# A change to a kernel

A Trainium2 kernel in raw Bass. Each change is traced through the code before it is run; then its result is given, and at the end why.

## The inputs

From the reference program:

~~~python
kernel_name = 'mk_prb_d1_jaxref_r8_dca872'
_drawn_inputs = setup_inputs
def setup_inputs(seed: int=0):
    np.random.seed(seed)
    _w = jnp.asarray
    def _L0_attn_setup():
        import jax, jax.numpy as jnp
        import numpy as np
        EMB = 128
        HEADS = 16
        HEAD_SIZE = EMB // HEADS
        B, T = (2, 256)
        key = jax.random.key(seed)
        k1, k2, k3 = jax.random.split(key, 3)
        x = jax.random.normal(k1, (B, T, EMB), dtype=jnp.float32)
        w_qkv = jax.random.normal(k2, (EMB, 3 * EMB), dtype=jnp.float32) * EMB ** (-0.5)
        w_proj = jax.random.normal(k3, (EMB, EMB), dtype=jnp.float32) * EMB ** (-0.5)
        b_proj = jnp.zeros((EMB,), dtype=jnp.float32)
        return {'x': x, 'w_qkv': w_qkv, 'w_proj': w_proj, 'b_proj': b_proj}
    _L0_attn_in = _L0_attn_setup()
    def _L0_ffn_setup():
        import jax, jax.numpy as jnp
        import numpy as np
        HIDDEN = 128
        INTER = 512
        N_EXPERTS = 8
        TOP_K = 2
        INIT_STD = 0.02
        key = jax.random.key(seed)
        ks = jax.random.split(key, 6)
        x = jax.random.normal(ks[0], (2, 128, HIDDEN), dtype=jnp.float32)
        Wg = jax.random.normal(ks[1], (N_EXPERTS, HIDDEN), dtype=jnp.float32) * INIT_STD
        W1 = jax.random.normal(ks[2], (N_EXPERTS, HIDDEN, INTER), dtype=jnp.float32) * INIT_STD
        b1 = jnp.zeros((N_EXPERTS, INTER), dtype=jnp.float32)
        W2 = jax.random.normal(ks[3], (N_EXPERTS, INTER, HIDDEN), dtype=jnp.float32) * INIT_STD
        b2 = jnp.zeros((N_EXPERTS, HIDDEN), dtype=jnp.float32)
        return {'x': x, 'Wg': Wg, 'W1': W1, 'b1': b1, 'W2': W2, 'b2': b2}
    _L0_ffn_in = _L0_ffn_setup()
    _d = {'L0_attn_x': _L0_attn_in['x'], 'L0_attn_w_qkv': _L0_attn_in['w_qkv'], 'L0_attn_w_proj': _L0_attn_in['w_proj'], 'L0_attn_b_proj': _L0_attn_in['b_proj'], 'L0_ffn_Wg': _L0_ffn_in['Wg'], 'L0_ffn_W1': _L0_ffn_in['W1'], 'L0_ffn_b1': _L0_ffn_in['b1'], 'L0_ffn_W2': _L0_ffn_in['W2'], 'L0_ffn_b2': _L0_ffn_in['b2']}
    _x0 = _d['L0_attn_x']
    _d['L0_attn_x'] = jax.random.normal(jax.random.fold_in(jax.random.key(seed), 1), (4, 1024, 128), dtype=_x0.dtype)
    del _x0
    return _d
def setup_inputs(seed=0):
    import zlib
    import numpy as np
    out = dict(_drawn_inputs(seed))
    spreads = {'L0_attn_b_proj': (0.0, 0.1), 'L0_ffn_b1': (0.0, 0.483), 'L0_ffn_b2': (0.0, 0.1)}
    factors = {}
    for name, (base, spread) in spreads.items():
        noise = np.random.default_rng([zlib.crc32(name.encode()), seed]).standard_normal(out[name].shape)
        drawn = base * np.exp(spread * noise) if base else spread * noise
        out[name] = jnp.asarray(drawn.astype(out[name].dtype))
    for name, factor in factors.items():
        out[name] = (out[name] * factor).astype(out[name].dtype)
    return out
~~~

## The kernel

This version passes the check below. Parts that the changes do not touch are left out, as marked.

~~~python
from contextlib import ExitStack
import concourse.bass as bass
import numpy as np
from concourse import mybir
F32 = mybir.dt.float32
F32R = mybir.dt.float32r
I32 = mybir.dt.int32
ACT = mybir.ActivationFunctionType
ALU = mybir.AluOpType
AX = mybir.AxisListType
B, T, C = 4, 1024, 128
TOK = B * T
P = 128
NT = TOK // P
TPB = T // P
H, D = 16, 8
HG = 4
G4 = H // HG
UNITS = B * G4
E, I = 8, 512
CH = I // P
W = 512
EPS = 1e-5
SCALE = float(D) ** -0.5
LOW = -3.0e38
MASKED = -1.0e30
BK = 256
TOPK = 2
NBLK = (TOPK * TOK - E) // BK + E
GB = 4
SLOTS = NBLK * BK
XW = C + 1
SPARE = 6
BACK = TOPK * TOK + SPARE * P
THR = TOK // BK
VD = D + 1
VPAD = 32
K_ID, K_MASK, K_U, K_ONE = 0, P, 2 * P, 3 * P
K_RANK = 4 * P
K_THR = K_RANK + E
K_LOWER = K_THR + THR
K_BLK = K_LOWER + E * E
K_DEST = K_BLK + NBLK
CONSTS = K_DEST + TOPK * NT + SPARE
SUB = [(0, j, P * j, W - P * j) for j in range(4)] + [(1, j, W, W) for j in range(4)] + \
      [(1, j, P * j, T - P * j) for j in range(4, TPB)]
NS = len(SUB)
DIAG = [s for s, (c, j, q, n) in enumerate(SUB) if q == P * j]
MAXES = [(i, 0, P * (i + 1), True, 0) for i in range(4)] + \
        [x for i in range(4, TPB) for x in ((i, 0, W, False, 1), (i, W, P * (i + 1) - W, True, 0))]
NM = HG * len(MAXES)
HALF_M = HG * 4
FFN_UNIT = list(range(3, UNITS - 1))
GROUP_OF = {u: f for f, u in enumerate(FFN_UNIT)}
NGRP = len(FFN_UNIT)
FIRST = [NBLK * f // NGRP for f in range(NGRP + 1)]
VG_TILES = [list(range(t, min(t + 3, NT))) for t in range(0, NT, 3)]
def blocks_of(f):
    return range(FIRST[f], FIRST[f + 1])
def uses(f, i):
    return sum(FIRST[g + 1] - FIRST[g] > i for g in range(f + 1))
def user_before(f, i):
    for g in range(f - 1, -1, -1):
        if FIRST[g + 1] - FIRST[g] > i:
            return g, FIRST[g] + i
    return None
def sent(lane, f):
    return len(range(lane, BK // P * FIRST[f], SPARE))
def half_of(f, i):
    return [b for b in blocks_of(f) if (b - FIRST[f]) // 2 == i]
def setup_parts():
    parts = [("weights",), ("stats", 0), ("stats", 1), ("norm", 0), ("xt", 0), ("xt", 1)]
    parts += [("qk", 0, j, c) for c in range(2) for j in range(2)]
    parts += [("relay", n) for n in range(2)] + [("clear",), ("fetch",), ("relay", 2)]
    parts += [("norm", 1), ("xt", 2), ("stats", 2), ("xt", 3), ("vg", 0), ("norm", 2), ("stats", 3), ("xt", 4), ("vg", 1),
              ("xt", 5), ("vg", 2), ("norm", 3), ("xt", 6), ("vg", 3), ("xt", 7)]
    maxima = [("max", 0, m) for m in range(HALF_M)]
    for r in range(4, len(VG_TILES)):
        parts += maxima[2 * r - 8:2 * r - 6] + [("vg", r)]
    parts += [("top_two",)] + maxima[14:] + [("negate", 0, 0), ("prefix",), ("rows", 0, 0), ("slots",)]
    parts += [("w1", e) for e in range(E)] + [("scatter", t, 0) for t in range(4)]
    return parts
def row_phase(n, s, maxima):
    low, high = [x for x in maxima if x[2] % HG < 2], [x for x in maxima if x[2] % HG >= 2]
    first = [(low, 1), (high, 0)] if len(low) >= len(high) else [(high, 0), (low, 1)]
    parts = []
    for beside, half in first:
        parts += beside[:1] + [("scores", n, s, half)] + beside[1:]
    return parts
def unit_parts(n):
    parts, f, nf = [], GROUP_OF.get(n), GROUP_OF.get(n + 1)
    ahead = [("max", n + 1, m) for m in range(NM)] if n + 1 < UNITS else []
    if n == 0:
        ahead = [("max", 0, m) for m in range(HALF_M, NM)] + ahead
    todo = list(ahead)
    def take(count):
        group, todo[:] = todo[:count], todo[count:]
        return group
    def after_maxima(group):
        out = []
        for x in group:
            if x[2] == HALF_M - 1 or x[2] == NM - 1:
                out.append(("negate", x[1], int(x[2] == NM - 1)))
        return out
    def late_values():
        if n > 0:
            parts.extend([("values", n - 1, NS - 1), ("evacuate", n - 1, 1)])
    if n >= 1 and n + 2 < UNITS:
        parts.append(("relay", n + 2))
    if f is not None:
        for b in blocks_of(f):
            parts.append(("hidden", f, b))
            if b - FIRST[f] == 1:
                late_values()
            group = take(12 // len(blocks_of(f)))
            parts.extend(group + after_maxima(group))
        if f + 1 < NGRP:
            parts.append(("load_up", f + 1))
    subs = [(b, u) for b in blocks_of(f) for u in range(BK // P)] if f is not None else []
    full_array = ("rows_in", "turn", "columns", "project", "qk", "down", "hidden")
    step_of = (2, 3, 4, 5, 7, 8) if len(subs) == 6 else range(2, 2 + len(subs))
    here = 0
    for s in range(NS):
        count = -(-len(todo) // (NS - s))
        if n == 0:
            count = 8 if s < 4 else 6
        group = take(count)
        if not any(x[0] in full_array for x in parts[here:]):
            parts.append(("warm", n, s))
        here = len(parts)
        parts.extend(row_phase(n, s, group[:4]))
        parts.extend(group[4:] + after_maxima(group))
        if s == 0 and f is None:
            late_values()
        if s > 0:
            parts.append(("values", n, s - 1))
        if s == 0 and n > 0:
            parts.append(("rows", n, 1))
        if s == 3 and n == 0:
            parts.append(("rows", 0, 1))
        if s == 7 and n + 1 < UNITS:
            parts.append(("rows", n + 1, 0))
        if s == 1 and n > 0:
            parts.append(("turn", n - 1, 1))
        if subs and s - 1 in step_of:
            parts.append(("send", f) + subs[step_of.index(s - 1)])
        if subs and s in step_of:
            parts.append(("down", f) + subs[step_of.index(s)])
        if s == 4:
            parts.append(("evacuate", n, 0))
        if s == 3 and n % G4 == 0 and n > 0:
            parts.append(("columns", n // G4 - 1, 1))
        if s == 6:
            parts.append(("turn", n, 0))
        if s in (5, 7) and (n == 6 or (n % G4 == 0 and n > G4)):
            parts.append(("project", 0 if n == 6 else n // G4 - 1, s // 2 - 2))
        if s in (2, 3, 4, 5) and n % G4 == 1 and n // G4 + 1 < B:
            parts.append(("qk", n // G4 + 1, s % 2, s // 2 - 1))
        if s == 8 and n % G4 == G4 - 1:
            parts.append(("columns", n // G4, 0))
        if s == 11 and n == UNITS - 1:
            parts.append(("project", B - 1, 0))
        if s == 9 and f is not None and f + 1 < NGRP:
            parts.append(("load_down", f + 1))
        if nf is not None and s == 7:
            parts.append(("load_rows", nf))
            if nf == 0:
                parts.extend([("reload",), ("load_up", 0), ("load_down", 0)])
        if nf is not None and s in (10, 11):
            parts.append(("rows_in", nf, s - 10))
        if n < 2:
            i = 4 + 30 * n + (5 * s + 1) // 2
            for x in range(i, 4 + 30 * n + (5 * s + 6) // 2):
                parts.append(("scatter", x, 0))
        if n == UNITS - 1 and s == 0:
            parts.extend(("fetch_back", b) for b in range(B))
        if n == UNITS - 1 and s in (4, 6, 8, 10):
            b = (4, 6, 8, 10).index(s)
            parts.append(("combine", b))
            if b < B - 1:
                parts.append(("store", b))
    return parts
def schedule():
    parts = setup_parts()
    for n in range(UNITS):
        parts += unit_parts(n)
    n = UNITS - 1
    parts += [("values", n, NS - 1), ("evacuate", n, 1), ("turn", n, 1),
              ("columns", B - 1, 1), ("project", B - 1, 1), ("store", B - 1)]
    scatters = iter([(t, k) for k in range(TOPK) for t in range(NT)])
    return [("scatter",) + next(scatters) if x[0] == "scatter" else x for x in parts]
SCHED = schedule()
FREES = {"xt": "D", "qk": "D", "vg": "A", "max": "D", "prefix": "D", "rows": "A", "turn": "D", "columns": "A",
         "project": "D", "rows_in": "D", "down": "D"}
AUX = [x for x in SCHED if x[0] in FREES]
AUXI = {x: i for i, x in enumerate(AUX)}
NEXT_AUX = {x: next((y for y in SCHED[i:] if y[0] in FREES), None) for i, x in enumerate(SCHED) if x[0] == "warm"}
WARM = 3
D_AFTER = {x: sum(FREES[y[0]] == "D" for y in AUX[:i + 1]) for i, x in enumerate(AUX)}
A_AFTER = {x: sum(FREES[y[0]] == "A" for y in AUX[:i + 1]) for i, x in enumerate(AUX)}
PAIRS = [x for x in SCHED if x[0] in ("scores", "hidden")]
PAIRI = {x: i for i, x in enumerate(PAIRS)}
HIGH = {x: i for i, x in enumerate(x for x in SCHED if x[0] in ("xt", "qk", "rows_in"))}
NORMS = {x: i for i, x in enumerate(x for x in SCHED if x[0] == "norm")}
STATS = {x: i for i, x in enumerate(x for x in SCHED if x[0] == "stats")}
XT = {x: i for i, x in enumerate(x for x in SCHED if x[0] == "xt")}
VALS = {x: i for i, x in enumerate(x for x in SCHED if x[0] == "values")}
EVAC = {x: i for i, x in enumerate(x for x in SCHED if x[0] == "evacuate")}
SELS = {x: i for i, x in enumerate(x for x in SCHED if x[0] == "scores" and x[2] in DIAG)}
TURNS = {x: i for i, x in enumerate(x for x in SCHED if x[0] == "turn")}
PROJ = {x: i for i, x in enumerate(x for x in SCHED if x[0] == "project")}
ROWS = {x: i for i, x in enumerate(x for x in SCHED if x[0] == "rows")}
RELAYS = [x for x in SCHED if x[0] == "relay"]
LAST_MAX = {(n, c): max(D_AFTER["max", n, m] for m in (range(HALF_M) if c == 0 else range(HALF_M, NM)))
            for n in range(UNITS) for c in range(2)}
def both(table, n, s):
    return max(table["scores", n, s, half] for half in range(2)) + 1
def wait(eng, sem, value):
    if value > 0:
        eng.wait_ge(sem, value)
def bcast(ap, n):
    return ap.unsqueeze(len(ap.shape)).to_broadcast([*ap.shape, n])
def mid(ap, n):
    return ap.unsqueeze(1).to_broadcast([ap.shape[0], n, ap.shape[1]])
def layer_kernel(nc, x, w_qkv, w_proj, b_proj, Wg, W1, b1, W2, b2, consts, out):
    ctx = ExitStack()
    with ctx:
        def sb(name, shape, dt=F32):
            return ctx.enter_context(nc.sbuf_tensor(name, shape, dt))
        def sem(name):
            return ctx.enter_context(nc.semaphore(name))
        cst = sb("cst", [P, CONSTS])
        ident, cmask = cst[:, K_ID:K_ID + P], cst[:, K_MASK:K_MASK + P]
        upper, ones = cst[:, K_U:K_U + P], cst[:, K_ONE:K_ONE + P]
        rank8, thr = cst[:, K_RANK:K_RANK + E], cst[:, K_THR:K_THR + THR]
        lower8 = cst[:, K_LOWER:K_LOWER + E * E].rearrange("p (a b) -> p a b", b=E)
        blk_no = cst[0:1, K_BLK:K_BLK + NBLK]
        dest = [cst[:, K_DEST + NT * k:K_DEST + NT * k + NT] for k in range(TOPK)]
        spare = cst[:, K_DEST + TOPK * NT:K_DEST + TOPK * NT + SPARE]
        wall = sb("wall", [P, 3 * C + E])
        wh, wl = sb("wh", [P, 3 * C + E], F32R), sb("wl", [P, 3 * C + E], F32R)
        wp, bp = sb("wp", [P, C]), sb("bp", [P, C])
        small, smallT = sb("small", [P, P]), sb("smallT", [P, 72])
        b1T, wgT = smallT[:, 0:32], smallT[:, 64:72]
        xrow = sb("xrow", [P, NT, XW])
        xn = xrow[:, :, 0:C]
        xh, xl = sb("xh", [P, TOK], F32R), sb("xl", [P, TOK], F32R)
        stats = sb("stats", [P, NT, 6])
        meanvar, rstd, veps, half_ = sb("meanvar", [P, NT, 2]), sb("rstd", [P, NT]), sb("veps", [P, NT]), sb("half", [P, E])
        kqh, kql = sb("kqh", [P, 2, T], F32R), sb("kql", [P, 2, T], F32R)
        kT = [sb(f"kT{i}", [P, T], F32R) for i in range(3)]
        qT = [sb(f"qT{i}", [P, T], F32R) for i in range(3)]
        zero = sb("zero", [P, C])
        v = sb("v", [P, NT * H * VD + VPAD])
        probs = sb("probs", [P, 2, HG, W])
        maxes, mrow = sb("maxes", [P, TPB, 3, HG]), sb("mrow", [P, 4, HG])
        mneg, mT = sb("mneg", [P, HG, D, 4]), sb("mT", [P, P])
        junk = sb("junk", [P, 3, P])
        ot, rden = sb("ot", [P, 2, W]), sb("rden", [P, 4, HG])
        attn, attnT = sb("attn", [P, TPB, G4, HG, D]), sb("attnT", [P, T])
        hid = sb("hid", [P, GB, CH, BK])
        w1b = [sb(f"w1b{i}", [P, 2, I], F32R) for i in range(GB)]
        w2b = [sb(f"w2b{i}", [P, CH, C]) for i in range(GB)]
        bias = [sb(f"bias{i}", [P, CH + C]) for i in range(GB)]
        xsin, back = sb("xsin", [P, 2 * GB, XW]), sb("back", [P, 2, 2 * GB], I32)
        xsh, xsl = sb("xsh", [P, GB * BK], F32R), sb("xsl", [P, GB * BK], F32R)
# ... lines 267 to 275 left out
        def gtile(i):
            return tmp[:, i * NT * E:(i + 1) * NT * E].rearrange("p (t e) -> p t e", e=E)
# ... lines 278 to 287 left out
        sc = [ctx.enter_context(nc.psum_tensor(f"sc{i}", [P, 2, W], F32)) for i in range(2)]
        aux = [ctx.enter_context(nc.psum_tensor(f"aux{i}", [P, W], F32)) for i in range(3)]
        ov = ctx.enter_context(nc.psum_tensor("ov", [P, W], F32))
        w1_scr = nc.dram_tensor("w1_scr", [E, P, 2 * I], F32, kind="Internal").ap()
        b_scr = nc.dram_tensor("b_scr", [E, P, CH + C], F32, kind="Internal").ap()
        xs = nc.dram_tensor("xs", [SLOTS, XW], F32, kind="Internal").ap()
        ys = nc.dram_tensor("ys", [BACK, C], F32, kind="Internal").ap()
# ... lines 295 to 314 left out
        dest_set, back_ready, returned = sem("dest_set"), sem("back_ready"), [sem(f"returned{i}") for i in range(SPARE)]
        comb1_done, comb2_done, stored = sem("comb1_done"), sem("comb2_done"), sem("stored")
        block = ctx.enter_context(nc.Block())
        def bank(part):
            return aux[AUXI[part] % 3]
        def pair(part):
            return sc[PAIRI[part] % 2]
        @block.sync
        def _(sp):
# ... lines 324 to 336 left out
            for part in SCHED:
                what = part[0]
                if what == "relay":
# ... lines 340 to 343 left out
                    else:
                        sp.wait_ge(sc_ready, both(PAIRI, n - 3, NS - 1))
                    if n % G4 == 0:
                        sp.wait_ge(aux_d, D_AFTER["qk", n // G4, 1, 1])
# ... lines 348 to 365 left out
                elif what == "w1":
                    e = part[1]
                    sp.wait_ge(w1l_done, e + 1)
                    sp.dma_start(w1_scr[e], w1b[e % GB][:, :, :].bitcast(F32).rearrange("p a i -> p (a i)")) \
                        .then_inc(w1_stored, 16)
                elif what == "reload":
                    sp.wait_ge(scattered, 16 * TOPK * NT)
                    for b in range(B):
                        sp.dma_start(res[:, TPB * b:TPB * b + TPB, :], x_v[:, b]).then_inc(reloaded[b], 16)
                elif what == "load_rows":
                    f = part[1]
                    if f == 0:
                        sp.wait_ge(scattered, 16 * TOPK * NT)
                    else:
                        sp.wait_ge(aux_ready, AUXI["rows_in", f - 1, 1] + 1)
                        sp.wait_ge(back_ready, f)
                    sp.dma_start(xsin[:, 0:2 * len(blocks_of(f)), :],
                                 xs[BK * FIRST[f]:BK * FIRST[f + 1]].rearrange("(t p) c -> p t c", p=P)) \
                        .then_inc(rows_loaded, 16)
                elif what == "load_up":
                    f = part[1]
                    if f == 0:
                        sp.wait_ge(slots_ready, 1)
                        sp.wait_ge(w1_stored, 16 * E)
                    for i, b in enumerate(blocks_of(f)):
                        if user_before(f, i):
                            sp.wait_ge(sc_ready, PAIRI[("hidden",) + user_before(f, i)] + 1)
                        experts[b] = sp.value_load(eb[0:1, b:b + 1], min_val=0, max_val=E - 1)
                        sp.dma_start(w1b[i][:, :, :].bitcast(F32).rearrange("p a i -> p (a i)"),
                                     w1_scr[bass.ds(experts[b], 1)].rearrange("o p f -> p (o f)")) \
                            .then_inc(up_loaded[i], 16)
                elif what == "load_down":
                    f = part[1]
                    if f == 0:
                        sp.wait_ge(b_stored, 32)
                    for i, b in enumerate(blocks_of(f)):
                        if user_before(f, i):
                            sp.wait_ge(aux_d, D_AFTER[("down",) + user_before(f, i) + (1,)])
                        sp.dma_start(w2b[i][:, :, :], W2[bass.ds(experts[b], 1)].rearrange("o (c p) h -> p (o c) h", p=P)) \
                            .then_inc(down_loaded[i], 16)
                        sp.dma_start(bias[i][:, :], b_scr[bass.ds(experts[b], 1)].rearrange("o p f -> p (o f)")) \
                            .then_inc(down_loaded[i], 16)
                elif what == "fetch_back":
                    b = part[1]
                    for lane in range(SPARE):
                        sp.wait_ge(returned[lane], 16 * sent(lane, NGRP))
                    sp.wait_ge(aux_ready, AUXI["qk", B - 1, 1, 1] + 1)
                    rows = ys[TOPK * T * b:TOPK * T * (b + 1)].rearrange("(t p k) c -> k p t c", p=P, k=TOPK)
                    for k in range(TOPK):
                        sp.dma_start(yg[k][:, TPB * b:TPB * b + TPB, :], rows[k]).then_inc(gathered[b], 16)
                elif what == "store":
                    b = part[1]
                    if b < B - 1:
                        sp.wait_ge(comb2_done, b + 1)
                    else:
                        sp.wait_ge(aux_d, D_AFTER["project", b, 1])
                    sp.dma_start(out_v[:, b], res[:, TPB * b:TPB * b + TPB, :]).then_inc(stored, 16)
            sp.wait_ge(stored, 16 * B)
        @block.gpsimd
        def _(pool):
            nc.gpsimd.memset(small[:, :], 0.0).then_inc(small_zero, 1)
            nc.gpsimd.memset(half_[:, :], -0.5).then_inc(pchain, 1)
            nc.gpsimd.memset(zrow[:, :, 0:C], 0.0)
            nc.gpsimd.memset(zero[:, :], 0.0).then_inc(zeroed, 1)
            for i in range(3):
                nc.gpsimd.memset(kT[i][:, :].bitcast(F32), 1.0).then_inc(zeroed, 1)
            chains = 1
            pool.wait_ge(c_loaded, 16)
            nc.gpsimd.tensor_copy(zrow[:, :, C], spare).then_inc(dest_set, 1)
            nc.gpsimd.tensor_copy(xrow[:, :, C], dest[0]).then_inc(dest_set, 1)
            for part in SCHED:
                what = part[0]
                if what == "stats":
                    i = part[1]
                    t = slice(TPB * i, TPB * i + TPB)
                    pool.wait_ge(mv_ready, i + 1)
                    nc.gpsimd.tensor_scalar(veps[:, t], meanvar[:, t, 1], EPS, None, ALU.add).then_inc(pchain, 1)
                    chains += 1
                    pool.wait_ge(pchain, chains)
                    nc.gpsimd.tensor_tensor(rstd[:, t], veps[:, t], half_[:, :], ALU.pow).then_inc(rstd_ready, 1)
                    if i == 1:
                        for k in range(3):
                            nc.gpsimd.memset(qT[k][:, :].bitcast(F32), 0.0).then_inc(zeroed, 1)
                        nc.gpsimd.memset(mneg[:, :, :, :], 0.0).then_inc(zeroed, 1)
                        nc.gpsimd.memset(v[:, :], 1.0).then_inc(zeroed, 1)
                elif what == "weights":
                    pool.wait_ge(wh_done, 1)
                    nc.gpsimd.tensor_tensor(wl[:, :], wall[:, :], wh[:, :].bitcast(F32), ALU.subtract).then_inc(wl_done, 1)
                elif what == "w1":
                    e = part[1]
                    pool.wait_ge(w1h_done, e + 1)
                    nc.gpsimd.tensor_tensor(w1b[e % GB][:, 1, :], w1_in[:, e, :], w1b[e % GB][:, 0, :].bitcast(F32),
                                            ALU.subtract).then_inc(w1l_done, 1)
                elif what == "scatter":
                    t, k = part[1:]
                    if (t, k) == (0, 0):
                        pool.wait_ge(slots_ready, 1)
                        pool.wait_ge(xn_ready, 2 * B)
                        pool.wait_ge(xs_zero, 16 * SPARE)
                    if (t, k) == (0, 1):
                        pool.wait_ge(scattered, 16 * NT)
                        nc.gpsimd.tensor_copy(xrow[:, :, C], dest[1]).then_inc(dest_set, 1)
                        pool.wait_ge(dest_set, 3)
                    nc.gpsimd.indirect_dma_start(
                        out=xs[:, :], out_offset=bass.IndirectOffsetOnAxis(ap=posi[:, k, t:t + 1], axis=0),
                        in_=xrow[:, t, :], in_offset=None).then_inc(scattered, 16)
                elif what == "scores" and part[2] in DIAG:
                    s, half = part[2:]
                    pool.wait_ge(sc_done, PAIRI[part] + 1)
# ... lines 475 to 477 left out
                elif what == "load_up":
                    f = part[1]
                    if f <= B:
                        b = f - 1
                        if b >= 0:
# ... lines 483 to 485 left out
                            for c in range(2):
                                dst = res[:, TPB * b + 4 * c:TPB * b + 4 * c + 4, :]
                                nc.gpsimd.tensor_tensor(dst, dst, mid(bp[:, :], 4), ALU.add).then_inc(based, 1)
                elif what == "rows_in" and part[2] == 1:
                    f = part[1]
                    subs = BK // P * len(blocks_of(f))
# ... lines 492 to 504 left out
        def _(act):
# ... lines 506 to 508 left out
            act.dma_start(small[64:72, :], Wg).then_inc(s_loaded, 16)
            for part in SCHED:
                what = part[0]
                if what == "weights":
# ... lines 513 to 544 left out
                elif what == "rows":
                    act.wait_ge(aux_ready, AUXI[part] + 1)
                    i = ROWS[part]
                    for c in range(2):
                        before = sum(1 for x, k in ROWS.items() if k < i and x[2] == c)
                        wait(act, rows_set[c], 16 * before)
                    nc.scalar.copy(mT[:, :].bitcast(F32R), bank(part)[:, 0:P]).then_inc(aux_a, 1)
                elif what == "scores":
# ... lines 553 to 557 left out
                    if s >= 2:
                        act.wait_ge(pv_done, VALS["values", n, s - 2] + 1)
                    elif n > 0:
                        act.wait_ge(pv_done, VALS["values", n - 1, NS - 2 + s] + 1)
                    nc.scalar.activation(probs[:, s % 2, 2 * half:2 * half + 2, 0:cols], pair(part)[:, :, 0:cols],
                                         ACT.Exp).then_inc(sc_done, 1)
                elif what == "hidden":
# ... lines 565 to 576 left out
                    last_.then_inc(sc_done, 1)
                elif what == "evacuate":
                    n, c = part[1:]
                    act.wait_ge(pv_done, VALS["values", n, 3 if c == 0 else NS - 1] + 1)
                    if ("turn", n - 1, c) in TURNS:
                        act.wait_ge(aux_ready, AUXI["turn", n - 1, c] + 1)
                    nc.scalar.copy(ot[:, c, :], ov[:, :]).then_inc(ot_evac, 1)
                elif what == "rows_in":
# ... lines 585 to 595 left out
        def _(pe):
            def aux_free(part):
                i = AUXI[part] - 3
                if i >= 0:
                    if FREES[AUX[i][0]] == "D":
                        pe.wait_ge(aux_d, D_AFTER[AUX[i]])
                    else:
                        pe.wait_ge(aux_a, A_AFTER[AUX[i]])
            def split_product(out_, wh_, wl_, mh, ml):
                nc.tensor.matmul(out_, wh_, mh, start=True, stop=False)
                nc.tensor.matmul(out_, wh_, ml, start=False, stop=False)
                return nc.tensor.matmul(out_, wl_, mh, start=False, stop=True)
            def split_tokens(dst, tok):
                nc.tensor.matmul(dst, xh[:, tok], wh[:, 2 * C:3 * C + E], start=True, stop=False)
                nc.tensor.matmul(dst, xh[:, tok], wl[:, 2 * C:3 * C + E], start=False, stop=False)
                return nc.tensor.matmul(dst, xl[:, tok], wh[:, 2 * C:3 * C + E], start=False, stop=True)
            pe.wait_ge(c_loaded, 16)
            pe.wait_ge(s_loaded, 32)
            nc.tensor.transpose(ov[:, 0:P], small[:, :], ident).then_inc(smallT_ready, 1)
            for part in SCHED:
                what = part[0]
                if what in FREES:
# ... lines 618 to 632 left out
                elif what == "vg":
                    for i, t in enumerate(VG_TILES[part[1]]):
                        tok = slice(P * t, P * t + P)
                        dst = bank(part)[:, (C + E) * i:(C + E) * (i + 1)]
# ... lines 637 to 657 left out
                elif what == "scores":
# ... lines 659 to 667 left out
                    last_.then_inc(sc_ready, 1)
                elif what == "values":
                    n, s = part[1:]
                    c, j, q, cols = SUB[s]
                    if j == 0 and ("evacuate", n - 1 + c, 1 - c) in EVAC:
                        pe.wait_ge(ot_evac, EVAC["evacuate", n - 1 + c, 1 - c] + 1)
                    if s in DIAG:
                        pe.wait_ge(sel_done, both(SELS, n, s))
# ... lines 676 to 683 left out
                elif what == "warm":
                    unit = NEXT_AUX[part]
                    if unit:
                        aux_free(unit)
                        for _ in range(WARM):
                            nc.tensor.matmul(bank(unit)[:, 0:P], ident, upper, start=True, stop=True)
                elif what == "turn":
                    n, c = part[1:]
                    pe.wait_ge(ot_evac, EVAC["evacuate", n, c] + 1)
                    for t in range(4):
                        last_ = nc.tensor.transpose(bank(part)[:, P * t:P * t + P], ot[:, c, P * t:P * t + P], ident)
                    last_.then_inc(aux_ready, 1)
                elif what == "columns":
                    b, c = part[1:]
                    pe.wait_ge(aux_d, D_AFTER["turn", G4 * b + G4 - 1, c])
                    for t in range(4):
                        last_ = nc.tensor.transpose(bank(part)[:, P * t:P * t + P],
# ... lines 701 to 740 left out
        def _(dve):
            links = [0]
            def link(ins):
                links[0] += 1
                ins.then_inc(chain, 1)
                dve.wait_ge(chain, links[0])
            def one_hot(dst, values_, top, rank):
                link(nc.vector.reduce_max(top, values_, axis=AX.X))
                link(nc.vector.tensor_tensor(eq, values_, bcast(top, E), ALU.is_equal))
                link(nc.vector.tensor_tensor(eq, eq, mid(rank8, NT), ALU.mult))
                link(nc.vector.reduce_max(rank, eq, axis=AX.X))
                link(nc.vector.tensor_tensor(dst, eq, bcast(rank, E), ALU.is_equal))
            def top_two():
                dve.wait_ge(aux_a, A_AFTER["vg", len(VG_TILES) - 1])
                nc.vector.memset(scan[0], 0.0)
                link(nc.vector.memset(scan[1], 0.0))
                one_hot(first1, logits, top1, c1)
                link(nc.vector.scalar_tensor_tensor(out=rest, in0=first1, scalar=LOW, in1=logits,
                                                    op0=ALU.mult, op1=ALU.add))
                one_hot(first2, rest, top2, c2)
                nc.vector.tensor_tensor(dlt, top2, top1, ALU.subtract).then_inc(dlt_ready, 1)
                sel = scan[0][:, 17:17 + NT, :]
                link(nc.vector.tensor_tensor(sel, first1, first2, ALU.add))
                nc.vector.reduce_sum(cnt8, sel.rearrange("p t e -> p e t"), axis=AX.X).then_inc(cnt_ready, 1)
            def slots():
                dve.wait_ge(aux_d, D_AFTER["prefix",])
                pre, tot = cnts[:, 0:E], cnts[:, E:2 * E]
                link(nc.vector.tensor_tensor(nbc, bcast(tot, THR), mid(thr, E), ALU.is_gt))
# ... lines 769 to 773 left out
                link(nc.vector.tensor_tensor(cuminc, cumex, nb, ALU.add))
                for i, d in enumerate((1, 2, 4, 8, 16)):
                    src, dst = scan[i % 2], scan[1 - i % 2]
                    link(nc.vector.tensor_tensor(dst[:, 16:16 + NT, :], src[:, 16:16 + NT, :],
                                                 src[:, 16 - d:16 - d + NT, :], ALU.add))
                link(nc.vector.tensor_tensor(slotv, scan[1][:, 16:16 + NT, :], mid(basep, NT), ALU.add))
                for k, first in enumerate((first1, first2)):
                    link(nc.vector.tensor_tensor(eq, first, slotv, ALU.mult))
                    link(nc.vector.reduce_sum(pos, eq, axis=AX.X))
# ... lines 783 to 787 left out
                link(nc.vector.tensor_copy(eb[:, :], ebf))
                dve.wait_ge(ex_ready, 1)
                link(nc.vector.tensor_scalar(den, ex, 1.0, None, ALU.add))
                link(nc.vector.reciprocal(r12[:, 0, :], den))
                nc.vector.tensor_tensor(r12[:, 1, :], ex, r12[:, 0, :], ALU.mult).then_inc(slots_ready, 1)
            def low_part(part, dst, high, cols):
                dve.wait_ge(high_done, HIGH[part] + 1)
                nc.vector.tensor_tensor(dst, bank(part)[:, 0:cols], high.bitcast(F32), ALU.subtract).then_inc(aux_d, 1)
            def negated_maxima(n, c):
                i = 2 * n + c
                dve.wait_ge(aux_d, LAST_MAX[n, c])
                wait(dve, aux_ready, AUXI["rows", n, 0] + 1 if c else (AUXI["rows", n - 1, 1] + 1 if n else 0))
                nc.vector.reduce_max(mrow[:, :, :], maxes[:, 4 * c:4 * c + 4].rearrange("p t s h -> p t h s"),
                                     axis=AX.X).then_inc(mrow_done, 1)
                dve.wait_ge(mrow_done, i + 1)
                hi = mneg[:, :, 0, :].rearrange("p h t -> p t h")
                lo = mneg[:, :, 1, :].rearrange("p h t -> p t h")
                nc.vector.tensor_scalar(hi.bitcast(F32R), mrow[:, :, :], -1.0, None, ALU.mult).then_inc(negh_done, 1)
                dve.wait_ge(negh_done, i + 1)
                nc.vector.scalar_tensor_tensor(out=lo.bitcast(F32R), in0=mrow[:, :, :], scalar=-1.0, in1=hi,
                                               op0=ALU.mult, op1=ALU.subtract).then_inc(mneg_ready, 1)
            nc.vector.memset(maxes[:, :, :, :], LOW)
            for part in SCHED:
                what = part[0]
                if what == "stats":
                    i = part[1]
                    dve.wait_ge(x_loaded[i], 16)
                    for t in range(TPB * i, TPB * i + TPB):
                        last_ = nc.vector.bn_stats(stats[:, t, :], xn[:, t, :])
# ... lines 817 to 820 left out
                elif what == "weights":
                    dve.wait_ge(c_loaded, 16)
                    dve.wait_ge(w_loaded, 48)
                    nc.vector.tensor_scalar(wall[:, C:2 * C], wall[:, C:2 * C], SCALE, None, ALU.mult)
                    dve.wait_ge(smallT_ready, 1)
                    nc.vector.tensor_copy(smallT[:, :], ov[:, 0:72]).then_inc(smallT_done, 1)
                    dve.wait_ge(smallT_done, 1)
                    nc.vector.tensor_copy(wall[:, 3 * C:3 * C + E], wgT).then_inc(wall_ready, 1)
                elif what == "norm":
                    i = part[1]
                    dve.wait_ge(mv_ready, i + 1)
                    dve.wait_ge(rstd_ready, i + 1)
                    for t in range(TPB * i, TPB * i + TPB):
                        last_ = nc.vector.tensor_scalar(xn[:, t, :], xn[:, t, :], meanvar[:, t, 0:1], rstd[:, t:t + 1],
                                                        ALU.subtract, ALU.mult)
                        if t % 4 == 3:
                            last_.then_inc(xn_ready, 1)
                elif what == "xt":
                    r = part[1]
                    low_part(part, xl[:, W * r:W * r + W], xh[:, W * r:W * r + W], W)
                elif what == "qk":
                    b, j, c = part[1:]
                    cols = slice(W * c, W * c + W)
                    low_part(part, kql[:, j, cols], kqh[:, j, cols], W)
                elif what == "max":
                    n, m = part[1:]
                    s, h = divmod(m, HG)
                    i, _, cols, diagonal, slot = MAXES[s]
                    dve.wait_ge(aux_ready, AUXI[part] + 1)
                    if not diagonal:
                        nc.vector.reduce_max(maxes[:, i, slot, h:h + 1], bank(part)[:, 0:cols], axis=AX.X).then_inc(aux_d, 1)
                    else:
                        if cols > P:
                            other = 1 if i < 4 else 2
                            nc.vector.reduce_max(maxes[:, i, other, h:h + 1], bank(part)[:, 0:cols - P], axis=AX.X)
                        nc.vector.tensor_tensor_reduce(out=junk[:, AUXI[part] % 3, :], in0=bank(part)[:, cols - P:cols],
                                                       in1=cmask, scale=1.0, scalar=LOW, op0=ALU.add, op1=ALU.max,
                                                       accum_out=maxes[:, i, 0, h:h + 1]).then_inc(aux_d, 1)
                elif what == "negate":
                    negated_maxima(*part[1:])
                elif what == "top_two":
                    top_two()
                elif what == "prefix":
                    dve.wait_ge(aux_ready, AUXI[part] + 1)
                    nc.vector.tensor_copy(cnts, bank(part)[:, 0:2 * E]).then_inc(aux_d, 1)
                elif what == "slots":
                    slots()
                elif what == "turn":
                    n, c = part[1:]
                    src = bank(part)[:, :].rearrange("p (t h r) -> p t h r", h=HG, r=32)
                    dve.wait_ge(aux_ready, AUXI[part] + 1)
                    nc.vector.reciprocal(rden[:, :, :], src[:, :, :, D]).then_inc(rden_done, 1)
                    dve.wait_ge(rden_done, TURNS[part] + 1)
                    nc.vector.tensor_tensor(attn[:, 4 * c:4 * c + 4, n % G4], src[:, :, :, 0:D], bcast(rden[:, :, :], D),
                                            ALU.mult).then_inc(aux_d, 1)
                elif what == "project":
                    b, c = part[1:]
                    dve.wait_ge(aux_ready, AUXI[part] + 1)
                    dve.wait_ge(based, 2 * b + c + 1)
                    if b == B - 1:
                        dve.wait_ge(comb2_done, B)
                    dst = res[:, TPB * b + 4 * c:TPB * b + 4 * c + 4, :]
                    nc.vector.tensor_tensor(dst, bank(part)[:, :].rearrange("p (t c) -> p t c", c=C), dst,
                                            ALU.add).then_inc(aux_d, 1)
                elif what == "rows_in":
                    f, i = part[1:]
                    cols = BK * len(half_of(f, i))
                    low_part(part, xsl[:, W * i:W * i + cols], xsh[:, W * i:W * i + cols], cols)
                elif what == "down":
                    f, b, u = part[1:]
                    i = b - FIRST[f]
                    dve.wait_ge(aux_ready, AUXI[part] + 1)
                    if i == 0 and u == 0:
                        for lane in range(SPARE):
                            wait(dve, returned[lane], 16 * sent(lane, f))
                    nc.vector.tensor_tensor(ysb[:, BK // P * i + u, :], bank(part)[:, 0:C], bias[i][:, CH:CH + C],
                                            ALU.add).then_inc(aux_d, 1)
                elif what == "combine":
                    b = part[1]
                    dve.wait_ge(gathered[b], 16 * TOPK)
                    if b < B - 1:
                        dve.wait_ge(aux_d, D_AFTER["project", b, 1])
                    else:
                        dve.wait_ge(based, 2 * B)
                    for k in range(TOPK):
                        if k == 1:
                            dve.wait_ge(comb1_done, b + 1)
                        for t in range(TPB * b, TPB * b + TPB):
                            last_ = nc.vector.scalar_tensor_tensor(out=res[:, t, :], in0=yg[k][:, t, :],
                                                                   scalar=r12[:, k, t:t + 1], in1=res[:, t, :],
                                                                   op0=ALU.mult, op1=ALU.add)
                        last_.then_inc((comb1_done, comb2_done)[k], 1)
_INS = ["L0_attn_x", "L0_attn_w_qkv", "L0_attn_w_proj", "L0_attn_b_proj", "L0_ffn_Wg", "L0_ffn_W1", "L0_ffn_b1",
        "L0_ffn_W2", "L0_ffn_b2"]
def shape_constants():
    c = np.zeros((P, CONSTS), np.float32)
    c[:, K_ID:K_ID + P] = np.eye(P)
    c[:, K_MASK:K_MASK + P] = np.triu(np.full((P, P), MASKED), 1)
    c[:, K_U:K_U + P] = np.triu(np.ones((P, P)), 1)
    c[:, K_ONE:K_ONE + P] = 1
    c[:, K_RANK:K_RANK + E] = np.arange(E, 0, -1)
    c[:, K_THR:K_THR + THR] = BK * np.arange(THR)
    c[:, K_LOWER:K_LOWER + E * E] = np.tril(np.ones((E, E)), -1).reshape(-1)
    c[:, K_BLK:K_BLK + NBLK] = np.arange(NBLK)
    for k in range(TOPK):
        c[:, K_DEST + NT * k:K_DEST + NT * k + NT] = TOPK * (P * np.arange(NT)[None, :] + np.arange(P)[:, None]) + k
    c[:, K_DEST + TOPK * NT:] = TOPK * TOK + P * np.arange(SPARE)[None, :] + np.arange(P)[:, None]
    return c
def kernel(**inputs):
    import concourse.bacc as bacc
    from concourse.bass_utils import run_bass_kernel_spmd
    nc = bacc.Bacc("TRN2", target_bir_lowering=False, num_devices=1)
    arrays, args = {}, []
    for name in _INS:
        a = np.ascontiguousarray(inputs[name])
        arrays[f"in_{name}"] = a
        args.append(nc.dram_tensor(f"in_{name}", a.shape, mybir.dt.from_np(a.dtype), kind="ExternalInput").ap())
    arrays["shape_consts"] = shape_constants()
    args.append(nc.dram_tensor("shape_consts", (P, CONSTS), F32, kind="ExternalInput").ap())
    args.append(nc.dram_tensor("out_0", (B, T, C), F32, kind="ExternalOutput").ap())
    layer_kernel(nc, *args)
    r = run_bass_kernel_spmd(nc, [arrays], core_ids=[0])
    return r.results[0]["out_0"]
~~~

## The check

Each version is built for the chip and then run in the instruction-level simulator with its race detector on. The run must end, and the outputs must be finite and agree with the reference within bounds. A version can fail by a data race, a semaphore race, a deadlock, NaN or inf, wrong values, a read of memory that it has not written, or a refusal by the build. The simulator fills memory that was never written with NaN and refuses most reads of bytes that still belong to an earlier tile. The race detector takes semaphore waits and drains, with what follows from them, as order. Queue order serves between TensorE's matmuls and transposes, except in the row-tile case below; on another engine it does not order a compute instruction's write after an earlier compute instruction's read, whatever the distance. It also counts as data races, when nothing orders them, two engines on one PSUM bank and 32-partition quadrant, reads included; two matmuls from different row tiles of one tiling mode into one bank and quadrant; and two Pool instructions in which different Q7 cores both read or both write the same 16 partitions, the cores being counted from each operand's start partition. A wait on an engine's compute instruction covers its earlier compute instructions. Most reads of SBUF or PSUM bytes last written under another tensor's name are refused, padding included.

## Change 1, to the kernel above

~~~diff
--- before.py
+++ after.py
@@ -50,7 +50,7 @@
         [x for i in range(4, TPB) for x in ((i, 0, W, False, 1), (i, W, P * (i + 1) - W, True, 0))]
 NM = HG * len(MAXES)
 HALF_M = HG * 4
-FFN_UNIT = list(range(3, UNITS - 1))
+FFN_UNIT = list(range(3, UNITS))
 GROUP_OF = {u: f for f, u in enumerate(FFN_UNIT)}
 NGRP = len(FFN_UNIT)
 FIRST = [NBLK * f // NGRP for f in range(NGRP + 1)]
@@ -172,20 +172,19 @@
             i = 4 + 30 * n + (5 * s + 1) // 2
             for x in range(i, 4 + 30 * n + (5 * s + 6) // 2):
                 parts.append(("scatter", x, 0))
-        if n == UNITS - 1 and s == 0:
-            parts.extend(("fetch_back", b) for b in range(B))
-        if n == UNITS - 1 and s in (4, 6, 8, 10):
-            b = (4, 6, 8, 10).index(s)
-            parts.append(("combine", b))
-            if b < B - 1:
-                parts.append(("store", b))
+        if n == UNITS - 1 and s == 9:
+            parts.extend(("fetch_back", b) for b in (3, 0, 1, 2))
+        if n == UNITS - 1 and s == 10:
+            parts.append(("combine", 3))
+        if n == UNITS - 1 and s == 11:
+            parts.extend([("combine", 0), ("store", 0), ("combine", 1), ("store", 1)])
     return parts
 def schedule():
     parts = setup_parts()
     for n in range(UNITS):
         parts += unit_parts(n)
     n = UNITS - 1
-    parts += [("values", n, NS - 1), ("evacuate", n, 1), ("turn", n, 1),
+    parts += [("values", n, NS - 1), ("evacuate", n, 1), ("combine", 2), ("store", 2), ("turn", n, 1),
               ("columns", B - 1, 1), ("project", B - 1, 1), ("store", B - 1)]
     scatters = iter([(t, k) for k in range(TOPK) for t in range(NT)])
     return [("scatter",) + next(scatters) if x[0] == "scatter" else x for x in parts]
~~~

### Trace

1. The diff, hunk by hunk.
 - `FFN_UNIT` becomes 3..15, so `NGRP` goes from 12 to 13. This alters `FIRST`, the group membership of some blocks (block 12 is the first), `w1b`/`w2b`/`bias` slot use, `xsin` widths, `sent(lane, f)`, and the down and send parts of unit 15.
 - In unit 15, `fetch_back` moves from s = 0 to s = 9, in batch order 3, 0, 1, 2. It touches `yg`, `returned` and `gathered[b]`.
 - The combines of unit 15 move from s = 4, 6, 8, 10 in order 0, 1, 2, 3 to order 3 (s = 10), 0 and 1 (s = 11). Stores 0 and 1 sit at s = 11. They touch `res`, `comb1_done`, `comb2_done` and `stored`.
 - `schedule()` places combine 2 and store 2 after the last evacuate, before the last turn.
 - No engine block changes.

2. Block numbers. `NBLK` = (8192 - 8)//256 + 8 = 31 + 8 = 39. With 13 groups, `FIRST[f]` = 3f, so every group has 3 blocks: group 0 has 0..2, group 6 has 18..20, group 12 has 36..38. Slots i are 0, 1, 2, inside `GB` = 4. `user_before(f, i)` is (f-1, 3(f-1)+i), which names a real hidden part and a real down part. No key error arises.

3. Does the thirteenth group get loaded? Unit 14 has f = 11 and f + 1 = 12 < 13, so `load_up` 12 follows its hiddens and `load_down` 12 comes at s = 9. `nf` = 12 gives `load_rows` 12 at s = 7 and `rows_in` at s = 10, 11. `half_of(12, 0)` has two blocks (512 columns) and `half_of(12, 1)` has one (256 columns). `xsin[:, 0:6]` fits its 8 rows. The waits `AUXI["rows_in", f - 1, 1] + 1` and `back_ready` f have producers in group 11, whose `rows_in` lie in unit 13; the Pool lines producing `back_ready` are partly left out. This closes as far as the print goes.

4. Unit 15 with a group. Its hiddens for blocks 36, 37, 38 come first; at `b - FIRST[f] == 1` `late_values()` appends values (14, 11) and evacuate (14, 1). `if s == 0 and f is None` no longer fires, so they appear once. `todo` is empty, so `take(4)` gives nothing. `subs` has 6 entries, so `step_of` = (2, 3, 4, 5, 7, 8); downs run at those steps and sends at 3, 4, 5, 6, 8, 9. The shape matches that of units 4 to 14.

5. Is `fetch_back` still behind all sends? The s = 9 send is appended before the `fetch_back` parts at s = 9. Its wait is `16 * sent(lane, NGRP)`, with `len(range(lane, 78, 6))` = 13 for each lane, and 13 groups times one tile per lane gives 13. The lines issuing the sends are left out, but counts and order agree. `gathered[b]` is one semaphore per batch, so fetching batch 3 first is harmless to that wait.

6. Are the `based` increments sufficient? `if f <= B` with b = f - 1 gives f = 1..4, two increments each, 8 in all. `dve.wait_ge(based, 2 * B)` needs 8. Those loads are in units 3 to 6. Closed.

7. Combine order against its semaphores. VectorE reaches combine 3 first, at s = 10. It passes `gathered[3]` at 32 and `based` at 8. For k = 0 it issues eight `scalar_tensor_tensor` instructions, and the last carries `then_inc((comb1_done, comb2_done)[k], 1)`, taking `comb1_done` from 0 to 1. For k = 1 the code says `dve.wait_ge(comb1_done, b + 1)` with b = 3, so the wait needs 4.

8. Who could raise it to 4? The only printed increment of `comb1_done` is the one in combine, one per combine, on VectorE itself. The other three are combines 0, 1 and 2, which stand after this wait in the same instruction stream. In the old order combine b was the (b+1)-th, so b + 1 was exactly met. Now the first combine asks for the fourth count. VectorE stays at 1 forever.

9. Does something else free it? The semaphore is not cleared in the printed code, and a wait in VectorE's stream holds everything behind it. Combine 0, which would have needed only 1, cannot be reached.

10. Project (3, 0), at s = 11, is appended before the s = 11 combines. Its VectorE code has `if b == B - 1: dve.wait_ge(comb2_done, B)`, needing 4. Only combine 3 stands before it, so at most 1 increment would exist. Even without step 7 this is a second stop of the same kind.

11. The stores. `sp.wait_ge(comb2_done, b + 1)` for store 0 needs 1, which combine 3 would have given rather than combine 0. That would leave store 0 able to read `res` of batch 0 before its combine. It is not reached, since `comb2_done` is still 0 when VectorE stops; combine 3 never runs its k = 1 loop.

12. Consequences on other engines. With VectorE stuck, `aux_d` does not advance past the parts before combine 3. SP waits at store 0 on `comb2_done`, and its final `stored` 64 never comes. TensorE can go on only until it needs `aux_d` for the later columns or project work. All of these stop.

13. Earlier faults considered. The moved groups use the same waits: `w1b[i]` behind the previous hidden of that slot, `w2b`/`bias` behind `aux_d` of the previous `("down", ..., 1)`, and `ysb` behind `returned` at 16 × `sent(lane, f)`, which is 16f per lane. `yg` is written later than before, with the same `aux_ready` wait. No new unordered access appears before unit 15, s = 10, and no buffer grows or operand changes form, so neither a space refusal nor an illegal operand is in view.

14. Weighing. The stop at `comb1_done >= 4` with a value of 1 is certain on every schedule, because waiter and only producer are one stream. The `comb2_done` stop at project (3, 0) lies behind it, and the store race is behind both. The version is expected to hang in the last unit.

Verdict before the run: it deadlocks (chance of passing: 2 in 100).

### Result

The version deadlocked.

~~~text
DeadlockException: Deadlock detected!
simulate(): machine quiescent with 22 timeline(s) still parked — deadlock:
  core 0 I-10345: parked on SemWait { wait: SyncWait { sync_type: semaphore, id: 144, ant_name: Some("aux_d"), wait_mode: sem_ge_imm, wait_value: Some(936), wait_reg: None }, receive_overhead_ns: 29 }
  core 0 I-13183: parked on SemWait { wait: SyncWait { sync_type: semaphore, id: 175, ant_name: Some("comb1_done"), wait_mode: sem_ge_imm, wait_value: Some(4), wait_reg: None }, receive_overhead_ns: 7 }
[cut]
~~~

## Trying a fix

Steps 7 and 8 found it: I-13183, `comb1_done` against 4, is VectorE in combine 3. `aux_d` 936 belongs to another waiter; the other twenty are cut. Combine b now has rank (b + 1) % B, so the three waits need that rank plus one, including those of steps 10 and 11.

~~~diff
--- before.py
+++ after.py
@@ -416,5 +416,5 @@
                     b = part[1]
                     if b < B - 1:
-                        sp.wait_ge(comb2_done, b + 1)
+                        sp.wait_ge(comb2_done, (b + 1) % B + 1)
                     else:
                         sp.wait_ge(aux_d, D_AFTER["project", b, 1])
@@ -878,5 +878,5 @@
                     dve.wait_ge(based, 2 * b + c + 1)
                     if b == B - 1:
-                        dve.wait_ge(comb2_done, B)
+                        dve.wait_ge(comb2_done, (b + 1) % B + 1)
                     dst = res[:, TPB * b + 4 * c:TPB * b + 4 * c + 4, :]
                     nc.vector.tensor_tensor(dst, bank(part)[:, :].rearrange("p (t c) -> p t c", c=C), dst,
@@ -904,5 +904,5 @@
                     for k in range(TOPK):
                         if k == 1:
-                            dve.wait_ge(comb1_done, b + 1)
+                            dve.wait_ge(comb1_done, (b + 1) % B + 1)
                         for t in range(TPB * b, TPB * b + TPB):
                             last_ = nc.vector.scalar_tensor_tensor(out=res[:, t, :], in0=yg[k][:, t, :],
~~~

Combines 3, 0, 1, 2 now wait for 1, 2, 3, 4 on `comb1_done`; stores 0, 1, 2 wait for 2, 3, 4 on `comb2_done`, and the last projects for 1, which covers combine 3. Each count has its producer ahead of its use. The remaining risk is a left-out line for the thirteenth group or a data race hidden by the hang. Buffers do not grow, so a pass is likely. Chance of passing: 87 in 100.

The patched version passed the check.

The run confirms that the three rank-based waits end the hang; it did not test the hunks alone, and the patched version was not run on a chip. It cures the fault without added order: project (3, 0) touches only batch 3 of `res`, so a count of 1 suffices. The thirteenth group, the late fetch and the combine order all stay. The expression `(b + 1) % B + 1` fits only the order 3, 0, 1, 2; another order needs all three waits recounted, though the one in `project` stays 1 while combine 3 comes first.

## Why change 1 failed

The deciding rule comes from the code: inside combine b, a wait for b + 1 on a count raised once per combine holds only while combine b is the (b+1)-th in `SCHED`. In the original kernel the combine order 0, 1, 2, 3 protected that wait and those in `store` and `project`.

A chip would hang too (not run): the Trainium skill's hang guide lists an unsatisfiable semaphore wait as a usual cause.

The trace in hindsight. The verdict before the run was right. Steps 7 and 8 decided it, and they hold. Recounted without change: 39 blocks, three per group, 13 tiles per lane, 8 `based` increments, final `stored` 64. Step 10's stop at project (3, 0) and step 11's early store of batch 0 were real faults never reached; the patched version has neither. Steps 3 and 5 leaned on left-out lines for `back_ready` and the sends, and step 13 had not seen every line touching `yg`; the pass of the patched version, which keeps the thirteenth group and the late fetch, settles those doubts for the simulator.

To carry over. When a change reorders parts that share a counting semaphore, recompute every wait whose count was taken from a part's place in the order (here `b + 1` and `B`) from the new position in the schedule, both in the part itself and in its consumers, on the same engine or on others.
